# A change to a kernel

A Trainium2 kernel in raw Bass. Each change is traced through the code before it is run; then its result is given, and at the end why.

## The inputs

From the reference program:

~~~python
kernel_name = 'mk_seq_preln_d1_jaxref_r4_84cfb2'
~~~

The reference program's inputs, by name, type and shape:

~~~text
L0_attn_x: float32 [16, 512, 256]
L0_attn_qkv_w: float32 [256, 768]
L0_attn_qkv_b: float32 [768]
L0_attn_proj_w: float32 [256, 256]
L0_attn_proj_b: float32 [256]
L0_attn_norm1_g: float32 [256]
L0_attn_norm1_b: float32 [256]
L0_attn_norm2_g: float32 [256]
L0_attn_norm2_b: float32 [256]
L0_attn_fc1_w: float32 [256, 1024]
L0_attn_fc1_b: float32 [1024]
L0_attn_fc2_w: float32 [1024, 256]
L0_attn_fc2_b: float32 [256]
L0_ffn_alpha: float32 []
L0_ffn_w_gate: float32 [256, 8]
L0_ffn_b_gate: float32 [8]
L0_ffn_W1m: float32 [256, 1024]
L0_ffn_b1m: float32 [1024]
L0_ffn_W2m: float32 [1024, 256]
L0_ffn_b2m: float32 [256]
L0_ffn_W1e: float32 [8, 256, 1024]
L0_ffn_b1e: float32 [8, 1024]
L0_ffn_W2e: float32 [8, 1024, 256]
L0_ffn_b2e: float32 [8, 256]
~~~

## The kernel

This version passes the check below. Parts that the changes do not touch are left out, as marked.

~~~python
from contextlib import ExitStack
import concourse.bass as bass
from concourse import mybir
P = 128
EPS = 1e-5
class Signal:
    def __init__(self, sem, per, unit=1):
        self.sem, self.per, self.unit = sem, per, unit
    def at(self, row, i=0):
        return (row * self.per + i + 1) * self.unit
    def all(self, row):
        return (row + 1) * self.per * self.unit
def build(nc, x, qkv_w, qkv_b, proj_w, proj_b, g1, b1, g2, b2, fc1_w, fc1_b, fc2_w, fc2_b,
# ... lines 14 to 16 left out
    ROWS, T, D = x.shape
    HID = fc1_w.shape[1]
    E = w_gate.shape[1]
    KD, KH, NT = D // P, HID // P, T // P
    HD, RAD = 16, 7
    HS = 4
    QB = P // HS
    NB = T // QB
    KW = 48
    G = 2
    PK = G * KW
    UB = NB // 2
    LEFT = 8
    ZW = LEFT + T + 26
# ... lines 31 to 33 left out
    RING = 4
# ... lines 35 to 44 left out
    with ExitStack() as ctx:
        def sb(name, shape, dt=f32):
            return ctx.enter_context(nc.sbuf_tensor(name, shape, dt))
        def pair(name, shape):
            return [sb(f"{name}_hi", shape, f32r), sb(f"{name}_lo", shape, f32r)]
        def signal(name, per=1, unit=1):
            return Signal(ctx.enter_context(nc.semaphore(f"s_{name}")), per, unit)
# ... lines 52 to 58 left out
        raw = sb("raw", [P, RING, CW])
        wx = pair("wx", [P, RING, CW])
        xin = sb("xin", [P, NT, D])
# ... lines 62 to 66 left out
        zT = pair("zT", [P, KD, ZW])
        z3 = pair("z3", [P, KD, T])
        kT = sb("kT", [P, ZW])
        qm = sb("qm", [P, 2, UB, HS * QB])
        kb = sb("kb", [P, 2, UB, G * KW])
        vs = sb("vs", [P, NT, D])
        tn = vs
        vb = sb("vb", [PK, HS, NT, KD, P])
        pr = sb("pr", [P, 2, UB, G, KW])
        pT = sb("pT", [P, UB, P])
        zf = [pT[:, 4 * c:4 * c + 4, :].rearrange("p b q -> p (b q)") for c in range(KD)]
        smax = sb("smax", [P, 2, UB * G])
        rinv = sb("rinv", [P, 2, UB * G])
        hf = sb("hf", [P, 3, T])
        hr = pair("hr", [P, 2, T])
# ... lines 82 to 88 stand in the diff
        bv = sb("bv", [P, D])
        bproj = sb("bproj", [P, D])
        bfc2 = sb("bfc2", [P, D])
# ... lines 92 to 99 left out
        mv = sb("mv", [P, 3, NT, 2])
        ve = sb("ve", [P, 2 * NT])
        rs = sb("rs", [P, 4 * NT])
# ... lines 103 to 112 left out
        psA = ctx.enter_context(nc.psum_tensor("psA", [P, 4, 512], f32))
# ... lines 114 to 142 left out
        def raw_piece(n):
# ... lines 144 to 147 left out
            v = raw[:, n % RING, 0:width]
            return v.rearrange("p (k n) -> p k n", k=inner) if inner else v
        small_in, rows_in = signal("small_in", 8, 16), signal("rows_in", 7, 16)
        praw = [signal(f"praw{s}", 1, 16) for s in range(RING)]
        eraw = [signal(f"eraw{s}", 2 * NX // RING, 16) for s in range(RING)]
        x_first = [signal(f"x_first{i}", 1, 16) for i in range(NT)]
        xload, store = signal("xload", 1, 16), signal("store", 2, 16)
        consts, zeroed, dzero = signal("consts"), signal("zeroed"), signal("dzero")
        small_ps, small_t = signal("small_ps"), signal("small_t")
        p_hi, p_lo, hbias_s, alpha_s = signal("p_hi"), signal("p_lo"), signal("hbias"), signal("alpha")
        up, gelu, h_hi, h_lo = signal("up"), signal("gelu"), signal("h_hi"), signal("h_lo")
# ... lines 159 to 164 stand in the diff
        vare, rstd = [signal(f"vare{n}", 2) for n in range(3)], [signal(f"rstd{n}", 1 if n == 0 else 2) for n in range(3)]
        tr1, t1_f0, t1_f1, t1_hi, t1_lo = signal("tr1", KD), signal("t1_f0"), signal("t1_f1"), signal("t1_hi", KD), signal("t1_lo", KD)
        qk, kT_s, kb_s, qm_even, qm_odd = signal("qk", 4), signal("kT", KD), signal("kb", 8), signal("qm_even", 8), signal("qm_odd", 8)
        val, vs_s, vb_in = signal("val", 2), signal("vs", 2), signal("vb_in", 12, 16)
        score, masked, smax_s, shifted = signal("score", 8), signal("masked", 8), signal("smax", 4), signal("shifted", 4)
        exped, ssum, rinv_s = signal("exped", 4), signal("ssum", 4), signal("rinv", 4)
        normed, trp, pT_s, av, aT_s = signal("normed", 4), signal("trp", 8), signal("pT", 8), signal("av", 8), signal("aT", 4 * HS)
        tA_hi, tA_lo, proj = signal("tA_hi", KD), signal("tA_lo", KD), signal("proj", 2)
        y_s, yb, x1 = signal("y", NT), signal("yb"), signal("x1", 2)
        tr2, t2_f0, t2_f1, t2_hi, t2_lo = signal("tr2", KD), signal("t2_f0"), signal("t2_f1"), signal("t2_hi", KD), signal("t2_lo", KD)
        sx_s, sxb, x2 = signal("sx"), signal("sxb"), signal("x2", 2)
        tr3, z3_hi, z3_lo = signal("tr3", KD), signal("z3_hi", KD), signal("z3_lo", KD)
        router, lg_s, m8_s, idx_s, tw_s, tanh_s = (signal(n) for n in ("router", "lg", "m8", "idx", "tw", "tanh"))
        gate_s, b1x_in, b2x_in, b2_s = signal("gate", 2), signal("b1x_in", 2, 16), signal("b2x_in", 2, 16), signal("b2", 2)
# ... lines 179 to 184 left out
        def chunk_weights(m):
            if m < KH:
                return ([[w[:, k, m * P:(m + 1) * P] for w in wm1] for k in range(KD)], [w[:, m, :] for w in wm2])
            s = (m - KH) % RING
# ... lines 189 to 199 left out
        def _(sp):
            def weights(a, b):
                for n in range(a, b):
                    s = n % RING
                    if n >= RING:
                        sp.wait_ge(p_lo.sem, split_value(n - RING))
                    sp.dma_start(raw_piece(n), pieces[n][0]).then_inc(praw[s].sem, 16)
            for i in range(NT):
                sp.dma_start(xin[:, i, :], x[0, i * P:(i + 1) * P, :]).then_inc(x_first[i].sem, 16)
# ... lines 209 to 214 left out
            def row(a):
# ... lines 216 to 221 left out
            def windows(t):
                sp.wait_ge(vs_s.sem, vs_s.all(t))
                if t:
                    sp.wait_ge(av.sem, av.all(t - 1))
                for s, key, at, n, tiles, back in (
                        (0, 0, P - LEFT, LEFT, range(1, NT), 1), (0, LEFT, 0, KW - LEFT, range(NT), 0),
                        (1, 0, QB - LEFT, KW, range(NT), 0), (2, 0, 2 * QB - LEFT, KW, range(NT), 0),
                        (3, 0, 3 * QB - LEFT, QB + LEFT, range(NT), 0), (3, QB + LEFT, 0, KW - QB - LEFT, range(0, NT - 1), -1)):
                    for gr in range(G):
                        dst = vb[KW * gr + key:KW * gr + key + n, s, tiles[0]:tiles[-1] + 1, :, 64 * gr:64 * gr + 64]
                        src = vs[at:at + n, tiles[0] - back:tiles[-1] + 1 - back, :].rearrange("p i (c g n) -> p i c g n", c=KD, g=G)[:, :, :, gr, :]
                        sp.dma_start(dst.rearrange("p i c n -> p (i c) n"), src.rearrange("p i c n -> p (i c) n")).then_inc(vb_in.sem, 16)
            def chosen(f, ex):
# ... lines 235 to 238 left out
                for e in range(2):
                    sp.dma_start(b2x[:, e, :], b2e[bass.ds(ex[e], 1), :].to_broadcast([P, D])).then_inc(b2x_in.sem, 16)
                    sp.dma_start(b1x[:, e, :], biases[:, bass.ds(ex[e], 1), :].rearrange("p a c -> p (a c)")).then_inc(b1x_in.sem, 16)
            weights(FIRST, 2 * RING)
            sp.wait_ge(zeroed.sem, 1)
            windows(0)
            weights(2 * RING, NPC)
            for t in range(ROWS + 1):
# ... lines 247 to 249 left out
                    ex = [sp.value_load(idx[0:1, e:e + 1], min_val=0, max_val=E - 1) for e in range(2)]
                loads = 0
                for q, (kind, m) in enumerate(ORDER):
# ... lines 253 to 262 stand in the diff
                            elif f:
                                sp.wait_ge(w_hi.sem, w_hi.at(f - 1, NX - RING + n))
                                sp.wait_ge(w_lo.sem, w_lo.at(f - 1, NX - RING + n))
                            else:
                                sp.wait_ge(p_lo.sem, split_value(NPC - 1))
                            sp.dma_start(raw[:, s, 0:KD * P].rearrange("p (k n) -> p k n", k=KD),
                                         W1e[bass.ds(ex[e], 1), :, c * P:(c + 1) * P].rearrange("a (k p) n -> p (a k) n", p=P)
                                         ).then_inc(eraw[s].sem, 16)
                            sp.dma_start(raw[:, s, KD * P:],
                                         W2e[bass.ds(ex[e], 1), c * P:(c + 1) * P, :].rearrange("a p n -> p (a n)")
                                         ).then_inc(eraw[s].sem, 16)
                            loads += 1
                    if q == SPLIT and t + 1 < ROWS:
                        sp.wait_ge(sx_s.sem, sx_s.at(t))
                        sp.wait_ge(y_s.sem, y_s.all(t))
                        sp.dma_start(xin[:, :, :], x[t + 1, :, :].rearrange("(i p) n -> p i n", p=P)).then_inc(xload.sem, 16)
                if f >= 0:
                    for h in range(2):
                        sp.wait_ge(acc_s.sem, acc_s.at(f, 4 + h))
                        sp.dma_start(out[f, h * T // 2:(h + 1) * T // 2, :].rearrange("(i p) n -> p i n", p=P),
# ... lines 283 to 285 left out
        def _(g):
            made = 0
            def const(ins):
                nonlocal made
                made += 1
                ins.then_inc(consts.sem, 1)
                g.wait_ge(consts.sem, made)
# ... lines 293 to 295 left out
            const(g.affine_select(out=ident[:, :], in_=ident[:, :], compare_op=ALU.not_equal, fill=1.0, base=0,
                                  pattern=[[-1, P]], channel_multiplier=1))
            const(g.memset(band[:, :], 0.0))
            for h in range(HS):
                v = band[QB * h:QB * h + QB, :]
                const(g.affine_select(out=v, in_=v, compare_op=ALU.is_ge, fill=-1e30, base=RAD - LEFT, pattern=[[1, KW]], channel_multiplier=-1))
                const(g.affine_select(out=v, in_=v, compare_op=ALU.is_ge, fill=-1e30, base=LEFT + RAD, pattern=[[-1, KW]], channel_multiplier=1))
            def power(row, n, adds, tiles=range(NT)):
# ... lines 304 to 306 left out
                g.wait_ge(mv_s[n].sem, mv_s[n].at(row, tiles[-1]))
                if n and half:
                    g.wait_ge(rstd[n].sem, rstd[n].at(row, 0))
                elif n == 2 and row + 1 < ROWS:
                    g.wait_ge(rstd[0].sem, rstd[0].at(row))
                elif n == 1 and row:
                    g.wait_ge(rstd[2].sem, rstd[2].all(row - 1))
                elif n == 0 and row:
                    g.wait_ge(rstd[1].sem, rstd[1].all(row - 1))
                for j, (a_, b_) in enumerate(adds):
                    g.tensor_scalar(ve[:, j * NT + lo:j * NT + lo + w], mv[:, n, lo:lo + w, 1], a_, b_, ALU.mult, ALU.add
                                    ).then_inc(vare[n].sem, 1)
                ww = w * len(adds)
                g.wait_ge(vare[n].sem, vare[n].at(row, half) if n else vare[n].at(row - 1, 1))
                if n == 2:
                    g.wait_ge(z_s.sem, z_s.at(row, NT - 1))
                elif n == 1:
                    g.wait_ge(z1_s.sem, z1_s.all(row))
                    if row:
                        g.wait_ge(z_s.sem, z_s.all(row - 1))
# ... lines 327 to 332 stand in the diff
                    g.wait_ge(mv_s[0].sem, mv_s[0].at(0, hi - 1))
                    n = (1 - j) * HALF + h
# ... lines 335 to 351 stand in the diff
                    dst = pieces[n][1]
                    g.wait_ge(p_hi.sem, split_value(n))
                    g.wait_ge(p_lo.sem, split_value(n - 1))
                    g.tensor_tensor(dst[1], raw_piece(n), dst[0].bitcast(f32), ALU.subtract).then_inc(p_lo.sem, 1)
            def split(t, n):
                f, s = t - 1, n % RING
                g.wait_ge(eraw[s].sem, eraw[s].at(f, 2 * (n // RING) + 1))
                if n >= RING:
                    g.wait_ge(down.sem, fc(t, KH + n - RING) + 1)
                elif f:
                    g.wait_ge(down.sem, fc(t - 1, NCH - RING + n) + 1)
                g.tensor_scalar(wx[0][:, s, :], raw[:, s, :], 1.0, 0.0, ALU.mult, ALU.add).then_inc(w_hi.sem, 1)
                g.wait_ge(w_hi.sem, w_hi.at(f, n))
                g.tensor_tensor(wx[1][:, s, :], raw[:, s, :], wx[0][:, s, :].bitcast(f32), ALU.subtract).then_inc(w_lo.sem, 1)
# ... lines 366 to 389 stand in the diff
                g.wait_ge(x1.sem, x1.all(t))
                g.wait_ge(t2_lo.sem, t2_lo.all(t))
                if t > 0:
                    g.wait_ge(acc0.sem, acc0.at(t - 1))
                g.tensor_tensor(sx[:, :, :], xin[:, :, :], y[:, :, :], ALU.add).then_inc(sx_s.sem, 1)
                g.wait_ge(sx_s.sem, sx_s.at(t))
                g.tensor_tensor(sx[:, :, :], sx[:, :, :], bfc2[:, :].unsqueeze(1).to_broadcast([P, NT, D]), ALU.add).then_inc(sxb.sem, 1)
            keys(0, 0)
            weights(4, 8)
            for t in range(ROWS + 1):
                for q in range(NQ + 2):
                    if t > 0 and q < NQ and ORDER[q][0] == "f" and 3 <= ORDER[q][1] < 3 + RING:
                        split(t, ORDER[q][1] - 3)
                    if t > 0 and q >= 2 and ORDER[q - 2][0] == "f" and KH <= ORDER[q - 2][1] < NCH - RING:
                        split(t, ORDER[q - 2][1] - KH + RING)
                    if t == ROWS:
                        continue
                    if q == 2:
# ... lines 408 to 418 stand in the diff
                            weights(13, 17)
                    elif q == SPLIT - 1:
# ... lines 421 to 427 left out
                            power(t, 2, EXTRA[:1], HALVES[h])
                    elif q == SPLIT + 10 and t + 1 < ROWS:
# ... lines 430 to 436 stand in the diff
                v.memset(z, 0.0).then_inc(dzero.sem, 1)
            for i in range(NT):
                v.wait_ge(x_first[i].sem, 16)
                v.bn_stats(st[:, i, :], xin[:, i, :]).then_inc(st_s[0].sem, 1)
                v.wait_ge(st_s[0].sem, st_s[0].at(0, i))
                v.bn_aggr(mv[:, 0, i, :], st[:, i, :]).then_inc(mv_s[0].sem, 1)
            v.wait_ge(small_ps.sem, 1)
            v.tensor_copy(smallT[:, :], psA[:, 0, 0:NSM]).then_inc(small_t.sem, 1)
            for i in range(NT):
                if i % 2 == 0:
                    v.wait_ge(rstd_first.sem, rstd_first.at(0, i * HALF // NT))
                v.tensor_scalar(tn[:, i, :], xin[:, i, :], mv[:, 0, i, 0:1], rs[:, NT + i:NT + i + 1], ALU.subtract, ALU.mult).then_inc(z1_s.sem, 1)
            for n in range(FIRST):
                dst = pieces[n][1]
                v.wait_ge(p_hi.sem, split_value(n))
                v.tensor_tensor(dst[1], raw_piece(n), dst[0].bitcast(f32), ALU.subtract).then_inc(p_lo.sem, 1)
            def stats(row, n, src, tiles=range(NT)):
                for i in tiles:
                    if n == 1 and row:
                        v.wait_ge(mv_s[2].sem, mv_s[2].at(row - 1, i))
                    elif n == 0:
                        v.wait_ge(mv_s[1].sem, mv_s[1].at(row - 1, i))
                    elif n == 2 and row + 1 < ROWS:
                        v.wait_ge(mv_s[0].sem, mv_s[0].at(row + 1, i))
                    v.bn_stats(st[:, i, :], src[:, i, :]).then_inc(st_s[n].sem, 1)
                for i in tiles:
                    v.wait_ge(st_s[n].sem, st_s[n].at(row, i))
                    if n == 1 and i == 0 and row:
                        v.wait_ge(rstd[1].sem, rstd[1].all(row - 1))
                    v.bn_aggr(mv[:, n, i, :], st[:, i, :]).then_inc(mv_s[n].sem, 1)
            def h_low(t, kind, m, q):
                c = fc(t, m) if kind == "f" else mc(t, m)
                v.wait_ge(h_hi.sem, c + 1)
                v.tensor_tensor(hr[1][:, c % 2, :], hf[:, c % 3, :], hr[0][:, c % 2, :].bitcast(f32), ALU.subtract).then_inc(h_lo.sem, 1)
            def gather(t, m):
                f, part = t - 1, m // KH
                for h in range(2):
# ... lines 474 to 484 left out
                    v.scalar_tensor_tensor(sl, psB[:, 2 + h, :], gates[:, part - 1:part] if part else al[:, 1:2], sl, ALU.mult, ALU.add).then_inc(acc_s.sem, 1)
            def gained_low(hi, lo, c, gained):
                v.wait_ge(hi.sem, hi.at(gained, c))
                v.tensor_tensor(zT[1][:, c, LEFT:LEFT + T], zf[c], zT[0][:, c, LEFT:LEFT + T].bitcast(f32), ALU.subtract).then_inc(lo.sem, 1)
            def gained_T(t, tr, f1, hi, lo, bank, gain, bias):
# ... lines 490 to 492 left out
                v.tensor_scalar(zf[1], psA[:, bank, :], smallT[:, gain + 1:gain + 2], smallT[:, bias + 1:bias + 2], ALU.mult, ALU.add).then_inc(f1.sem, 1)
                for c in range(KD):
                    gained_low(hi, lo, c, t)
            def plain_low(t, c, bank, hi, lo, dst, off):
                v.wait_ge(hi.sem, hi.at(t, c))
                v.tensor_tensor(dst[1][:, c, off:off + T], psA[:, bank, :], dst[0][:, c, off:off + T].bitcast(f32), ALU.subtract).then_inc(lo.sem, 1)
            def query_blocks(t, u):
                c, th = divmod(u, 2)
# ... lines 501 to 506 left out
                for s in range(HS):
                    v.tensor_scalar(qm[:, th, :, s * QB:(s + 1) * QB], src, smallT[:, oQK + c:oQK + c + 1], hmask[:, s:s + 1],
                                    ALU.add, ALU.mult).then_inc(qm_even.sem, 1)
            def values(t, n):
                v.wait_ge(val.sem, val.at(t, n))
                v.wait_ge(tr1.sem, tr1.all(t))
                v.tensor_tensor(vs[:, 2 * n:2 * n + 2, :], psA[:, 2 if n else 0, :].rearrange("p (i n) -> p i n", n=D),
                                bv[:, :].unsqueeze(1).to_broadcast([P, 2, D]), ALU.add).then_inc(vs_s.sem, 1)
            def mask(t, u):
                for h in range(2):
# ... lines 517 to 521 left out
                    v.scalar_tensor_tensor(
                        pr[:, u % 2, 4 * h:4 * h + 4, :, :].rearrange("p b g k -> p (b g) k"),
                        psA[:, h, 0:4 * G * KW].rearrange("p (n k) -> p n k", k=KW), HD ** -0.5,
                        band[:, :].unsqueeze(1).to_broadcast([P, 4 * G, KW]), ALU.mult, ALU.add).then_inc(masked.sem, 1)
            def shift(t, u):
                th, s = u % 2, unit_scores(u)
                v.wait_ge(masked.sem, masked.at(t, 2 * u + 1))
                v.tensor_reduce(smax[:, th, :], s, AX.X, ALU.max).then_inc(smax_s.sem, 1)
                v.wait_ge(smax_s.sem, smax_s.at(t, u))
                v.tensor_tensor(s, s, smax[:, th, :].unsqueeze(2).to_broadcast([P, UB * G, KW]), ALU.subtract).then_inc(shifted.sem, 1)
            def normalise(t, u):
                th, s = u % 2, unit_scores(u)
                v.wait_ge(exped.sem, exped.at(t, u))
                v.tensor_reduce(smax[:, th, :], s, AX.X, ALU.add).then_inc(ssum.sem, 1)
                v.wait_ge(ssum.sem, ssum.at(t, u))
                v.reciprocal(rinv[:, th, :], smax[:, th, :]).then_inc(rinv_s.sem, 1)
                v.wait_ge(rinv_s.sem, rinv_s.at(t, u))
                v.tensor_tensor(s, s, rinv[:, th, :].unsqueeze(2).to_broadcast([P, UB * G, KW]), ALU.mult).then_inc(normed.sem, 1)
            def attended(t, u):
                c, th = divmod(u, 2)
                v.wait_ge(av.sem, av.at(t, 2 * u + 1))
                if t:
                    v.wait_ge(tr3.sem, tr3.all(t - 1))
                src = psA[:, 2:4, :].rearrange("p h (b s q) -> p (h b) s q", s=HS, q=QB)
                dst = aT[:, c, th * UB * QB:(th + 1) * UB * QB].rearrange("p (b q) -> p b q", q=QB)
                for s in range(HS):
                    if s:
                        v.wait_ge(aT_s.sem, aT_s.at(t, HS * u + s - 1))
                        v.scalar_tensor_tensor(dst, src[:, :, s, :], hmask[:, s:s + 1], dst, ALU.mult, ALU.add).then_inc(aT_s.sem, 1)
                    else:
                        v.tensor_scalar(dst, src[:, :, s, :], hmask[:, s:s + 1], None, ALU.mult).then_inc(aT_s.sem, 1)
            def attended_low(t, c):
                v.wait_ge(tA_hi.sem, tA_hi.at(t, c))
                v.tensor_tensor(zT[1][:, c, LEFT:LEFT + T], aT[:, c, :], zT[0][:, c, LEFT:LEFT + T].bitcast(f32), ALU.subtract).then_inc(tA_lo.sem, 1)
            def norm2_stats(t):
                for h in range(2):
# ... lines 558 to 560 left out
                    v.tensor_tensor(sl, sl, psA[:, 2 + h, :], ALU.add).then_inc(x1.sem, 1)
                    v.wait_ge(x1.sem, x1.at(t, h))
                    stats(t, 1, y, HALVES[h])
            def norm2_apply(t, h):
                v.wait_ge(rstd[1].sem, rstd[1].at(t, h))
                v.wait_ge(tA_hi.sem, tA_hi.all(t))
                v.wait_ge(tA_lo.sem, tA_lo.all(t))
                for i in HALVES[h]:
                    v.tensor_scalar(tm[:, i, :], y[:, i, :], mv[:, 1, i, 0:1], rs[:, 2 * NT + i:2 * NT + i + 1], ALU.subtract, ALU.mult).then_inc(z_s.sem, 1)
            def norm3_stats(t):
                for h in range(2):
# ... lines 572 to 574 left out
                    v.tensor_tensor(sl, sl, psA[:, 2 + h, :], ALU.add).then_inc(x2.sem, 1)
                    v.wait_ge(x2.sem, x2.at(t, h))
                    stats(t, 2, sx, HALVES[h])
            def norm3_apply(t):
                v.wait_ge(tr2.sem, tr2.all(t))
                for i in range(NT):
                    if i % 2 == 0:
                        v.wait_ge(rstd[2].sem, rstd[2].at(t, i * 2 // NT))
                    v.tensor_scalar(tm[:, i, :], sx[:, i, :], mv[:, 2, i, 0:1], rs[:, 3 * NT + i:3 * NT + i + 1], ALU.subtract, ALU.mult).then_inc(z_s.sem, 1)
# ... lines 584 to 589 stand in the diff
                for i in range(NT):
                    v.tensor_scalar(tn[:, i, :], xin[:, i, :], mv[:, 0, i, 0:1], rs[:, NT + i:NT + i + 1], ALU.subtract, ALU.mult).then_inc(z1_s.sem, 1)
            def choose(t):
                v.wait_ge(router.sem, router.at(t))
                v.scalar_tensor_tensor(lg[:, :], psA[:, 1, 0:E], 1.0 / T, bg[:, :], ALU.mult, ALU.add).then_inc(lg_s.sem, 1)
# ... lines 595 to 597 left out
                if t:
                    v.wait_ge(eraw[RING - 1].sem, eraw[RING - 1].all(t - 1))
                v.max_index(idx[:, :], m8[:, :], lg[:, :]).then_inc(idx_s.sem, 1)
                v.tensor_tensor(tw[:, 0:1], m8[:, 0:1], m8[:, 1:2], ALU.subtract).then_inc(tw_s.sem, 1)
            def route_gates(f):
# ... lines 603 to 605 left out
                for k in range(2):
                    v.tensor_scalar(gates[:, k:k + 1], tw[:, 1:2], al[:, 2 + k:3 + k], al[:, 2:3], ALU.mult, ALU.add).then_inc(gate_s.sem, 1)
            def route_bias(f):
                v.wait_ge(b2x_in.sem, b2x_in.all(f))
                v.wait_ge(gate_s.sem, gate_s.all(f))
                v.scalar_tensor_tensor(b2x[:, 0, :], b2x[:, 0, :], gates[:, 0:1], b2main[:, :], ALU.mult, ALU.add).then_inc(b2_s.sem, 1)
                v.wait_ge(b2_s.sem, b2_s.at(f, 0))
                v.scalar_tensor_tensor(b2x[:, 0, :], b2x[:, 1, :], gates[:, 1:2], b2x[:, 0, :], ALU.mult, ALU.add).then_inc(b2_s.sem, 1)
                v.wait_ge(b2_s.sem, b2_s.all(f))
                v.wait_ge(x2.sem, x2.all(f))
                if f:
# ... lines 617 to 622 stand in the diff
                v.tensor_scalar(hbias[:, c, :], hmask[:, :], smallT[:, oQK + c:oQK + c + 1], None, ALU.mult).then_inc(hbias_s.sem, 1)
            query_blocks(0, 0)
            v.wait_ge(rows_in.sem, rows_in.all(0))
# ... lines 626 to 628 left out
            for k in range(2):
                v.tensor_scalar(al[:, 2 + k:3 + k], al[:, 1:2], k - 0.5, 0.5 - k, ALU.mult, ALU.add).then_inc(alpha_s.sem, 1)
            v.tensor_scalar(b2main[:, :], b2main[:, :], al[:, 1:2], None, ALU.mult).then_inc(alpha_s.sem, 1)
            v.wait_ge(alpha_s.sem, 4)
            for t in range(ROWS + 1):
                f = t - 1
# ... lines 635 to 644 stand in the diff
                        if f >= 0:
                            route_gates(f)
                        if t < ROWS:
                            mask(t, 0)
                            shift(t, 0)
                            values(t, 1)
# ... lines 651 to 691 stand in the diff
                        norm3_stats(t)
                    elif q == SPLIT + 10 and t < ROWS:
                        if t + 1 < ROWS:
# ... lines 695 to 704 left out
        def _(a):
            for n in range(FIRST):
                a.dma_start(raw_piece(n), pieces[n][0]).then_inc(praw[n].sem, 16)
            def weights_high(lo, hi):
                for n in range(lo, hi):
                    a.wait_ge(praw[n % RING].sem, 16 * (n // RING + 1))
                    a.activation(pieces[n][1][0], raw_piece(n), ACT.Copy).then_inc(p_hi.sem, 1)
# ... lines 712 to 718 stand in the diff
                c = fc(t, m) if kind == "f" else mc(t, m)
                if kind == "m":
                    src, func, bias = psA[:, m % 2, :], ACT.Gelu, smallT[:, oF + m:oF + m + 1]
                else:
                    src, func = psB[:, m % 2, :], ACT.Gelu_apprx_tanh
                    bias = smallT[:, oM + m:oM + m + 1] if m < KH else b1x[:, (m - KH) // KH, m % KH:m % KH + 1]
# ... lines 725 to 729 left out
                a.activation(hf[:, c % 3, :], src, func, bias=bias).then_inc(gelu.sem, 1)
# ... lines 731 to 734 left out
            def gained_T(t, tr, f0, f1, hi, bank, gain, bias):
                a.wait_ge(tr.sem, tr.at(t, 0))
                a.activation(zf[0], psA[:, bank, :], ACT.Identity, bias=smallT[:, bias:bias + 1], scale=smallT[:, gain:gain + 1]).then_inc(f0.sem, 1)
                for c in range(KD):
                    a.wait_ge((f1 if c else f0).sem, (f1 if c else f0).at(t))
                    a.activation(zT[0][:, c, LEFT:LEFT + T], zf[c], ACT.Copy).then_inc(hi.sem, 1)
            def keys(t, c):
                j = KD + c
                a.wait_ge(qk.sem, qk.at(t, 2 * c))
                if c:
                    a.wait_ge(kb_s.sem, kb_s.at(t, 3))
                elif t:
                    a.wait_ge(kb_s.sem, kb_s.all(t - 1))
                a.activation(kT[:, LEFT:LEFT + T], psA[:, 2 if c else 0, :], ACT.Identity, bias=smallT[:, oQK + j:oQK + j + 1]).then_inc(kT_s.sem, 1)
            def query_blocks(t, u):
                c, th = divmod(u, 2)
# ... lines 751 to 753 left out
                elif t:
                    a.wait_ge(score.sem, score.at(t - 1, 2 * (u + 2) + 1))
                src = psA[:, 3 if c else 1, th * UB * QB:(th + 1) * UB * QB].rearrange("p (b q) -> p b q", q=QB)
# ... lines 757 to 762 stand in the diff
                a.activation(s, s, ACT.Exp).then_inc(exped.sem, 1)
            def turned(t, u):
                for h in range(2):
                    a.wait_ge(trp.sem, trp.at(t, 2 * u + h))
                    if u:
                        a.wait_ge(av.sem, av.at(t, 2 * (u - 1) + h))
                    else:
                        a.wait_ge(t1_lo.sem, t1_lo.all(t))
                    a.activation(pT[0:PK, 4 * h:4 * h + 4, :].rearrange("p b q -> p (b q)"), psA[0:PK, h, :], ACT.Copy).then_inc(pT_s.sem, 1)
            def attended_high(t, c):
                a.wait_ge(aT_s.sem, aT_s.at(t, 2 * HS * (c + 1) - 1))
# ... lines 774 to 776 left out
                a.activation(zT[0][:, c, LEFT:LEFT + T], aT[:, c, :], ACT.Copy).then_inc(tA_hi.sem, 1)
# ... lines 778 to 783 left out
            for t in range(ROWS + 1):
                f = t - 1
                for q in range(NQ + 2):
                    if q < NQ and there(ORDER[q][0], t):
                        hidden(t, *ORDER[q])
                    if q == 0 and f >= 0:
                        a.wait_ge(tw_s.sem, tw_s.at(f))
                        a.activation(tw[:, 1:2], tw[:, 0:1], ACT.Tanh, scale=0.5).then_inc(tanh_s.sem, 1)
                    if t == ROWS:
                        continue
                    if q == 2:
                        exp(t, 0)
# ... lines 796 to 823 stand in the diff
                        table(ACT.Gelu)
                    elif t == 0 and SPLIT + 2 <= q < SPLIT + 6:
# ... lines 826 to 836 left out
                    elif q == NQ:
# ... lines 838 to 840 left out
                        for c in range(KD):
                            a.wait_ge(tr3.sem, tr3.at(t, c))
                            a.activation(z3[0][:, c, :], psA[:, 2 + c, :], ACT.Identity, accum_out=msum[:, c:c + 1]).then_inc(z3_hi.sem, 1)
        @block.tensor
        def _(pe):
# ... lines 846 to 906 left out
            def scores(t, u):
                th = u % 2
                pe.wait_ge((qm_odd if u % 2 else qm_even).sem, (qm_odd if u % 2 else qm_even).at(t, 4 * (u // 2) + 3))
                pe.wait_ge(kb_s.sem, kb_s.at(t, 2 * u + 1))
                for h in range(2):
                    if u == 0 and h == 0:
                        pe.wait_ge(vs_s.sem, vs_s.at(t, 0))
                    elif u == 0:
                        pe.wait_ge(qm_odd.sem, qm_odd.at(t, 3))
                        if t:
                            pe.wait_ge(lg_s.sem, lg_s.at(t - 1))
                    elif u == 1:
                        pe.wait_ge(masked.sem, masked.at(t, h))
                    else:
                        pe.wait_ge(pT_s.sem, pT_s.at(t, 2 * (u - 2) + h))
                    for j in range(4):
                        b = 4 * h + j
                        last = pe.matmul(psA[:, h, j * PK:(j + 1) * PK], qm[:, th, b, :], kb[:, th, b, :], start=True, stop=True)
                    last.then_inc(score.sem, 1)
            def turn(t, u):
                th = u % 2
                pe.wait_ge(normed.sem, normed.at(t, u))
                for h in range(2):
                    if u < 3:
                        pe.wait_ge(masked.sem, masked.at(t, 2 * (u + 1) + h))
                    else:
                        pe.wait_ge(pT_s.sem, pT_s.at(t, 4 + h))
                    for j in range(4):
                        last = pe.transpose(psA[0:PK, h, j * P:(j + 1) * P], pr[:, th, 4 * h + j, :, :].rearrange("p g k -> p (g k)"), ident[:, :])
                    last.then_inc(trp.sem, 1)
            def attend(t, u):
                c, th = divmod(u, 2)
                if u:
                    pe.wait_ge(aT_s.sem, aT_s.at(t, HS * u - 1))
# ... lines 941 to 945 left out
                for h in range(2):
                    pe.wait_ge(pT_s.sem, pT_s.at(t, 2 * u + h))
                    for j in range(4):
                        last = pe.matmul(psA[:, 2 + h, j * P:(j + 1) * P], vb[:, j, 2 * th + h, c, :], pT[0:PK, 4 * h + j, :], start=True, stop=True)
                    last.then_inc(av.sem, 1)
            def project(t):
                pe.wait_ge(tA_lo.sem, tA_lo.all(t))
                pe.wait_ge(aT_s.sem, aT_s.all(t))
                for h in range(2):
                    for j in range(2):
                        i = 2 * h + j
                        for k in range(KD):
                            last = three(pe, psA[:, 2 + h, j * D:(j + 1) * D], [z[:, k, LEFT + i * P:LEFT + (i + 1) * P] for z in zT],
# ... lines 959 to 963 left out
                    last = pe.matmul(psA[:, 1, 0:E], msum[:, k:k + 1].to_broadcast([P, P]), wg[:, k, :], start=k == 0, stop=k == KD - 1)
                last.then_inc(router.sem, 1)
# ... lines 966 to 972 stand in the diff
            pe.wait_ge(p_hi.sem, split_value(1))
            warm(6)
# ... lines 975 to 981 left out
            for t in range(ROWS + 1):
                f = t - 1
                for q in range(NQ + 2):
# ... lines 985 to 990 left out
                    if q == 0:
                        scores(t, 0)
# ... lines 993 to 995 left out
                    elif q == 1:
                        scores(t, 1)
                    elif q == 2:
                        pe.wait_ge(vs_s.sem, vs_s.all(t))
                        project_qk(t, 1, 1, 2)
                    elif q == 3:
# ... lines 1002 to 1030 stand in the diff
                            transposes(tr2, c, tm, c)
                        if t == 0:
                            pe.wait_ge(p_lo.sem, split_value(12))
# ... lines 1034 to 1047 left out
                    elif q == NQ + 1:
# ... lines 1049 to 1053 left out
                            pe.wait_ge(gelu.sem, mc(t, KH - 1) + 1)
                        route(t)
                        if t == 0:
# ... lines 1057 to 1063 stand in the diff
        'L0_ffn_b2m', 'L0_ffn_W1e', 'L0_ffn_b1e', 'L0_ffn_W2e', 'L0_ffn_b2e']
def kernel(**inputs):
    import numpy as np
# ... lines 1067 to 1081 left out
~~~

## The check

Each version is built for the chip and then run in the instruction-level simulator with its race detector on. The run must end, and the outputs must be finite and agree with the reference within bounds. A version can fail by a data race, a semaphore race, a deadlock, NaN or inf, wrong values, a read of memory that it has not written, or a refusal by the build. The simulator fills memory that was never written with NaN and refuses most reads of bytes that still belong to an earlier tile.

## Change 1, to the kernel above

~~~diff
--- before.py
+++ after.py
@@ -82,7 +82,7 @@
         ident = sb("ident", [P, P])
         band = sb("band", [P, KW])
         hmask = sb("hmask", [P, HS])
-        gmask = sb("gmask", [P, G])
+        nb = sb("nb", [P, NT])
         hbias = sb("hbias", [P, KD, HS])
         one = sb("one", [1, 1])
         nil = sb("nil", [1, 1])
@@ -159,6 +159,7 @@
         down_1, down = signal("down_1"), signal("down")
         w_hi, w_lo = signal("w_hi", NX), signal("w_lo", NX)
         acc_s, acc0 = signal("acc", 6), signal("acc0")
+        nb_s = signal("nb")
         z1_s, z_s = signal("z1", NT), signal("z", 2 * NT)
         st_s, mv_s = [signal(f"st{n}", NT) for n in range(3)], [signal(f"mv{n}", NT) for n in range(3)]
         vare_first, rstd_first = signal("vare_first", 2 * HALF), signal("rstd_first", 2 * HALF)
@@ -253,10 +254,10 @@
                     if kind == "f" and f >= 0:
                         while loads < NX and loads < m + RING + 1:
                             n, s, e, c = loads, loads % RING, loads // KH, loads % KH
-                            if n == RING:
+                            if n == 0:
                                 chosen(f, ex)
-                                if t < ROWS:
-                                    windows(t)
+                            elif n == RING and t < ROWS:
+                                windows(t)
                             if n >= RING:
                                 sp.wait_ge(w_hi.sem, w_hi.at(f, n - RING))
                                 sp.wait_ge(w_lo.sem, w_lo.at(f, n - RING))
@@ -327,6 +328,12 @@
                 elif row:
                     g.wait_ge(y_s.sem, y_s.all(row - 1))
                 g.tensor_tensor(rs[:, to:to + ww], ve[:, lo:lo + ww], mhalf[:, 0:ww], ALU.pow).then_inc(rstd[n].sem, 1)
+            const(g.memset(hmask[:, :], 1.0))
+            for h in range(2):
+                v = hmask[64 * h:64 * h + 64, :]
+                const(g.affine_select(out=v, in_=v, compare_op=ALU.is_ge, fill=0.0, base=0, pattern=[[-HD, HS]], channel_multiplier=1))
+                const(g.affine_select(out=v, in_=v, compare_op=ALU.is_ge, fill=0.0, base=HD - 1, pattern=[[HD, HS]], channel_multiplier=-1))
+            assert made == N_CONST, made
             for j, (a_, b_) in ((1, EXTRA[1]), (0, EXTRA[0])):
                 for h in range(HALF):
                     lo, hi = HALVES[h][0], HALVES[h][-1] + 1
@@ -335,17 +342,8 @@
                     g.tensor_scalar(ve[:, j * NT + lo:j * NT + hi], mv[:, 0, lo:hi, 1], a_, b_, ALU.mult, ALU.add).then_inc(vare_first.sem, 1)
                     g.wait_ge(vare_first.sem, vare_first.at(0, n))
                     g.tensor_tensor(rs[:, j * NT + lo:j * NT + hi], ve[:, j * NT + lo:j * NT + hi], mhalf[:, 0:hi - lo], ALU.pow).then_inc(rstd_first.sem, 1)
-            const(g.memset(hmask[:, :], 1.0))
-            for h in range(2):
-                v = hmask[64 * h:64 * h + 64, :]
-                const(g.affine_select(out=v, in_=v, compare_op=ALU.is_ge, fill=0.0, base=0, pattern=[[-HD, HS]], channel_multiplier=1))
-                const(g.affine_select(out=v, in_=v, compare_op=ALU.is_ge, fill=0.0, base=HD - 1, pattern=[[HD, HS]], channel_multiplier=-1))
-            const(g.memset(gmask[:, :], 1.0))
-            const(g.affine_select(out=gmask[:, 0:1], in_=gmask[:, 0:1], compare_op=ALU.is_ge, fill=0.0, base=63, pattern=[[0, 1]], channel_multiplier=-1))
-            const(g.affine_select(out=gmask[:, 1:2], in_=gmask[:, 1:2], compare_op=ALU.is_ge, fill=0.0, base=-64, pattern=[[0, 1]], channel_multiplier=1))
-            assert made == N_CONST, made
             g.memset(vb[:, :, :, :, :], 0.0).then_inc(zeroed.sem, 1)
-            g.wait_ge(dzero.sem, 6)
+            g.wait_ge(dzero.sem, 7)
             g.wait_ge(rows_in.sem, rows_in.all(0))
             def weights(a, b):
                 for n in range(a, b):
@@ -366,24 +364,17 @@
             def keys(t, c):
                 for th in range(2):
                     u = 2 * c + th
-                    first = kT[:, th * UB * QB:th * UB * QB + 1]
-                    win = bass.AP(first.tensor, first.offset, [first.ap[0], [QB, UB], [1, KW]])
                     g.wait_ge(kT_s.sem, kT_s.at(t, c))
                     if c:
                         g.wait_ge(score.sem, score.at(t, 2 * (u - 2) + 1))
                     elif t:
                         g.wait_ge(score.sem, score.at(t - 1, 2 * (u + 2) + 1))
                     for gr in range(G):
-                        g.tensor_scalar(kb[:, th, :, gr * KW:(gr + 1) * KW], win, gmask[:, gr:gr + 1], None, ALU.mult).then_inc(kb_s.sem, 1)
-            def norm1_y(t):
-                if t:
-                    g.wait_ge(sx_s.sem, sx_s.at(t - 1))
-                if t:
-                    g.wait_ge(rstd[0].sem, rstd[0].at(t - 1))
-                else:
-                    g.wait_ge(rstd_first.sem, rstd_first.all(0))
-                for i in range(NT):
-                    g.tensor_scalar(y[:, i, :], xin[:, i, :], mv[:, 0, i, 0:1], rs[:, i:i + 1], ALU.subtract, ALU.mult).then_inc(y_s.sem, 1)
+                        first = kT[64 * gr:64 * gr + 64, th * UB * QB:th * UB * QB + 1]
+                        win = bass.AP(first.tensor, first.offset, [first.ap[0], [QB, UB], [1, KW]])
+                        g.tensor_scalar(kb[64 * gr:64 * gr + 64, th, :, gr * KW:(gr + 1) * KW], win, 1.0, 0.0, ALU.mult, ALU.add).then_inc(kb_s.sem, 1)
+                        g.wait_ge(kb_s.sem, kb_s.at(t, 2 * u + gr))
+            def norm1_bias(t):
                 g.wait_ge(y_s.sem, y_s.all(t))
                 g.tensor_tensor(y[:, :, :], y[:, :, :], bproj[:, :].unsqueeze(1).to_broadcast([P, NT, D]), ALU.add).then_inc(yb.sem, 1)
             def shortcut(t):
@@ -408,11 +399,11 @@
                         keys(t, 1)
                         if t == 0:
                             weights(8, 10)
-                            norm1_y(0)
+                            norm1_bias(0)
                             weights(10, 13)
-                    elif q == 8 and t:
-                        norm1_y(t)
-                    elif q == 15:
+                    elif q == 7 and t:
+                        norm1_bias(t)
+                    elif q == 14:
                         for h in range(2):
                             power(t, 1, EXTRA[:1], HALVES[h])
                         if t == 0:
@@ -430,7 +421,7 @@
                         keys(t + 1, 0)
         @block.vector
         def _(v):
-            zeros = [kT[:, 0:LEFT], kT[:, LEFT + T:ZW]]
+            zeros = [kT[:, 0:LEFT], kT[:, LEFT + T:ZW], kb[:, :, :, :].rearrange("p h b k -> p (h b k)")]
             for z in zT:
                 zeros += [z[:, :, 0:LEFT].bitcast(f32), z[:, :, LEFT + T:ZW].bitcast(f32)]
             for z in zeros:
@@ -584,6 +575,11 @@
             def norm1_stats(row):
                 v.wait_ge(xload.sem, xload.at(row - 1))
                 stats(row, 0, xin)
+            def shifts(row):
+                v.wait_ge(*((rstd[0].sem, rstd[0].at(row - 1)) if row else (rstd_first.sem, rstd_first.all(0))))
+                if row:
+                    v.wait_ge(y_s.sem, y_s.all(row - 1))
+                v.scalar_tensor_tensor(nb[:, :], mv[:, 0, :, 0], -1.0, rs[:, 0:NT], ALU.mult, ALU.mult).then_inc(nb_s.sem, 1)
             def norm1_z(row):
                 v.wait_ge(rstd[0].sem, rstd[0].at(row - 1))
                 v.wait_ge(vb_in.sem, vb_in.all(row - 1))
@@ -617,6 +613,7 @@
                     v.wait_ge(store.sem, store.all(f - 1))
                 v.tensor_tensor(acc[:, :, :], sx[:, :, :], b2x[:, 0, :].unsqueeze(1).to_broadcast([P, NT, D]), ALU.add).then_inc(acc0.sem, 1)
             gained_T(0, tr1, t1_f1, t1_hi, t1_lo, 1, oG1, oB1)
+            shifts(0)
             v.wait_ge(consts.sem, N_CONST)
             v.wait_ge(small_t.sem, 1)
             for c in range(KD):
@@ -635,10 +632,13 @@
                 for q in range(NQ + 2):
                     if q >= 2 and there(ORDER[q - 2][0], t) and ORDER[q - 2][0] == "f" and ORDER[q - 2][1] % KH == KH - 1:
                         gather(t, ORDER[q - 2][1])
-                    if q == 10 and t < ROWS:
-                        normalise(t, 2)
-                    elif q == 16 and t < ROWS:
-                        norm2_apply(t, 1)
+                    if t < ROWS:
+                        if q == 3:
+                            normalise(t, 0)
+                        elif q == 9:
+                            normalise(t, 2)
+                        elif q == 15:
+                            norm2_apply(t, 1)
                     if q < NQ and there(ORDER[q][0], t):
                         h_low(t, *ORDER[q], q)
                     if q == 0:
@@ -651,41 +651,41 @@
                     elif q == 1 and t < ROWS:
                         mask(t, 1)
                         shift(t, 1)
+                    elif q == 2 and f >= 0:
+                        route_bias(f)
                     elif q == 3 and t < ROWS:
-                        normalise(t, 0)
+                        normalise(t, 1)
                     elif q == 4 and t < ROWS:
                         query_blocks(t, 2)
-                        normalise(t, 1)
-                    elif q == 5 and f >= 0:
-                        route_bias(f)
-                    elif q == 6 and t < ROWS:
+                    elif q == 5 and t < ROWS:
                         mask(t, 2)
                         shift(t, 2)
+                    elif q == 6 and t < ROWS:
+                        attended(t, 0)
                     elif q == 7 and t < ROWS:
-                        attended(t, 0)
-                    elif q == 8 and t < ROWS:
                         mask(t, 3)
                         shift(t, 3)
+                    elif q == 8 and t < ROWS:
+                        attended(t, 1)
                     elif q == 9 and t < ROWS:
-                        attended(t, 1)
+                        attended_low(t, 0)
                     elif q == 10 and t < ROWS:
-                        attended_low(t, 0)
+                        normalise(t, 3)
                     elif q == 11 and t < ROWS:
-                        normalise(t, 3)
+                        attended(t, 2)
                     elif q == 12 and t < ROWS:
-                        attended(t, 2)
-                    elif q == 13 and t < ROWS:
                         attended(t, 3)
                         attended_low(t, 1)
-                    elif q == 15 and t < ROWS:
+                    elif q == 14 and t < ROWS:
                         norm2_stats(t)
                         norm2_apply(t, 0)
-                    elif q == 17 and t < ROWS:
+                    elif q == 16 and t < ROWS:
                         gained_T(t, tr2, t2_f1, t2_hi, t2_lo, 1, oG2, oB2)
                     elif q == SPLIT + 4 and t + 1 < ROWS:
                         norm1_stats(t + 1)
                     elif q == SPLIT + 6 and t + 1 < ROWS:
                         norm1_z(t + 1)
+                        shifts(t + 1)
                     elif q == SPLIT + 8 and t + 1 < ROWS:
                         gained_T(t + 1, tr1, t1_f1, t1_hi, t1_lo, 1, oG1, oB1)
                     elif q == SPLIT + 9 and t < ROWS:
@@ -712,7 +712,7 @@
             weights_high(0, FIRST)
             a.wait_ge(small_t.sem, 1)
             a.wait_ge(consts.sem, 4)
-            a.wait_ge(dzero.sem, 6)
+            a.wait_ge(dzero.sem, 7)
             def table(func):
                 a.activation(nil[:, :], one[:, :], func)
             def hidden(t, kind, m):
@@ -757,6 +757,12 @@
                 for s in range(HS):
                     a.activation(qm[:, th, :, s * QB:(s + 1) * QB], src, ACT.Identity, bias=hbias[:, c, s:s + 1], scale=hmask[:, s:s + 1]
                                  ).then_inc(qm_odd.sem, 1)
+            def norm1_y(t):
+                if t:
+                    a.wait_ge(sx_s.sem, sx_s.at(t - 1))
+                a.wait_ge(nb_s.sem, nb_s.at(t))
+                for i in range(NT):
+                    a.activation(y[:, i, :], xin[:, i, :], ACT.Identity, bias=nb[:, i:i + 1], scale=rs[:, i:i + 1]).then_inc(y_s.sem, 1)
             def exp(t, u):
                 s = unit_scores(u)
                 a.wait_ge(shifted.sem, shifted.at(t, u))
@@ -796,28 +802,30 @@
                         exp(t, 1)
                     elif q == 3:
                         keys(t, 1)
-                    elif q == 5:
+                    elif q == 4:
                         turned(t, 0)
                         query_blocks(t, 3)
-                    elif q == 7:
+                    elif q == 5:
+                        norm1_y(t)
+                    elif q == 6:
                         turned(t, 1)
                         if t == 0:
                             weights_high(8, 12)
-                    elif q == 9:
+                    elif q == 8:
                         exp(t, 2)
                         exp(t, 3)
                         attended_high(t, 0)
                         if t == 0:
                             weights_high(12, 13)
+                    elif q == 10:
+                        turned(t, 2)
                     elif q == 11:
-                        turned(t, 2)
+                        turned(t, 3)
                     elif q == 12:
-                        turned(t, 3)
-                    elif q == 13:
                         attended_high(t, 1)
                         if t == 0:
                             weights_high(13, 17)
-                    elif q == 17:
+                    elif q == 16:
                         a.wait_ge(proj.sem, proj.all(t))
                         gained_T(t, tr2, t2_f0, t2_f1, t2_hi, 0, oG2, oB2)
                     elif q == SPLIT - 1:
@@ -966,7 +974,7 @@
             def warm(n):
                 for _ in range(n):
                     pe.matmul(psB[:, 0, :], wqkv[0][:, 0, 0:P], wqkv[0][:, 0, 0:T], start=True, stop=True)
-            WARM = {1: 10, 4: 14, 5: 5, 6: 3, 8: 4, 9: 10, 10: 6, 11: 3, 12: 4, 13: 14, 15: 14, 17: 8}
+            WARM = {1: 10, 3: 5, 4: 3, 5: 5, 8: 11, 10: 3, 11: 4, 12: 12, 14: 12, 16: 8}
             pe.wait_ge(z1_s.sem, z1_s.all(0))
             for c in range(KD):
                 transposes(tr1, c, tn, c)
@@ -1002,29 +1010,29 @@
                         if t:
                             pe.wait_ge(z3_lo.sem, z3_lo.all(t - 1))
                         project_qk(t, 1, 0, 3)
+                    elif q == 4:
+                        turn(t, 0)
                     elif q == 5:
-                        turn(t, 0)
+                        scores(t, 2)
                     elif q == 6:
-                        scores(t, 2)
-                    elif q == 7:
                         attend(t, 0)
                         turn(t, 1)
+                    elif q == 7:
+                        scores(t, 3)
                     elif q == 8:
-                        scores(t, 3)
-                    elif q == 9:
                         attend(t, 1)
+                    elif q == 10:
+                        turn(t, 2)
                     elif q == 11:
-                        turn(t, 2)
-                    elif q == 12:
                         attend(t, 2)
                         turn(t, 3)
-                    elif q == 13:
+                    elif q == 12:
                         attend(t, 3)
                         if t == 0:
                             pe.wait_ge(p_lo.sem, split_value(4))
-                    elif q == 15:
+                    elif q == 14:
                         project(t)
-                    elif q == 17:
+                    elif q == 16:
                         pe.wait_ge(z_s.sem, z_s.at(t, NT - 1))
                         for c in range(KD):
                             pe.wait_ge(pT_s.sem, pT_s.at(t, 6 + c))
@@ -1057,7 +1065,7 @@
                             pe.wait_ge(p_lo.sem, split_value(NPC - 1))
                     if t == 0 and q in WARM:
                         warm(WARM[q])
-N_CONST = 21
+N_CONST = 18
 _INS = ['L0_attn_x', 'L0_attn_qkv_w', 'L0_attn_qkv_b', 'L0_attn_proj_w', 'L0_attn_proj_b', 'L0_attn_norm1_g',
         'L0_attn_norm1_b', 'L0_attn_norm2_g', 'L0_attn_norm2_b', 'L0_attn_fc1_w', 'L0_attn_fc1_b', 'L0_attn_fc2_w',
         'L0_attn_fc2_b', 'L0_ffn_alpha', 'L0_ffn_w_gate', 'L0_ffn_b_gate', 'L0_ffn_W1m', 'L0_ffn_b1m', 'L0_ffn_W2m',
~~~

### Trace

1. Hunks in order.
   - Buffers: `gmask` [P,2] goes, `nb` [P,4] comes. One new semaphore, `nb_s`.
   - SP: `chosen(f, ex)` moves from `n == RING` to `n == 0`; `windows(t)` stays at `n == RING`.
   - GpSimd preamble: the five `hmask` consts move ahead of the `rstd_first` loop, three `gmask` consts go, and the `dzero` wait goes from 6 to 7.
   - `keys` writes only partitions 64*gr to 64*gr+63 of `kb`. GpSimd `norm1_y` shrinks to `norm1_bias`, moving from q 8 to 7; the power step moves from q 15 to 14.
   - Vector: a memset of all `kb`, new `shifts`, and many slots one earlier; `route_bias` moves from q 5 to 2.
   - ACT: `norm1_y` at q 5, others one earlier.
   - PE: turns, scores, attends, project and tr2 one earlier; new `WARM`. `N_CONST` goes from 21 to 18.

2. Constants. Three `const(...)` calls go and none is added, so 21 - 3 = 18. The assertion follows the `hmask` loop, and the `rstd_first` loop makes no `const` call. Vector waits for `consts` 18 before it reads `hmask` for `hbias`. ACT's wait for 4 is unaffected. The move puts five consts before `rstd_first`, each waiting only on GpSimd's own count, so it only delays.

3. `dzero`. The list holds two `kT` pads, `kb`, and two pads for each of two `zT` halves: 3 + 4 = 7. GpSimd and ACT both wait for 7. All increments come from Vector in order.

4. Does `kb` hold defined bytes where `keys` no longer writes? For gr = 0, partitions 0-63 columns 0-47 are written; for gr = 1, partitions 64-127 columns 48-95. The other two quarters hold the memset's 0.0, which the old mask product also gave. The memset covers 2*8*96 = 1536 elements, every column of the tensor. No later line shown writes the zero quarters. The first GpSimd write follows `g.wait_ge(dzero.sem, 7)`, and PE reads after `kb_s`, so memset, GpSimd write and PE read form a chain.

5. Window operand. `first = kT[64 * gr:64 * gr + 64, ...]` gives a dim 0 of 64 partitions starting at 0 or 64, with later steps of 32 and 1 inside the row. The highest column is 256 + 7*32 + 48 = 528, below ZW = 546. The later dims stay inside one partition's row, as the Trainium skill's SBUF page requires. Source and destination start at the same partition, so each GpSimd core works on its own sixteen.

6. `kb_s` count. Per unit two increments, eight per row. The new wait `kb_s.at(t, 2 * u + gr)` is 8t + 2u + gr + 1, exactly the count after that instruction: 1 for t = 0, u = 0, gr = 0, and 8 for u = 3, gr = 1. It closes.

7. Values of the new y. `shifts` gives (mean * -1) * rs[0:NT]; ACT computes rs*x + nb, which is (x - mean)*rs. The old code used `rs[:, i:i + 1]`, the same columns. The Trainium skill's ScalarE page gives func(scale*in + bias) with per-partition pointers for both, so the operands are legal.

8. Who orders `nb`, `rs`, `mv`, `xin` at t = 0? `shifts(0)` waits `rstd_first.all(0)`, and GpSimd reached that after `mv_s[0]`, so the mean written by `bn_aggr` is complete even though it is on the same engine. ACT waits `nb_s.at(0)` = 1, which carries the `x_first` waits of Vector with it. At row 1, `rstd[0].at(0)` plays the same part and `norm1_stats` waited `xload`.

9. Overwrites on the next row. `nb` is rewritten after `y_s.all(row - 1)`. `rs[0:NT]` is rewritten by `power(row, 0)` after `elif row: g.wait_ge(y_s.sem, y_s.all(row - 1))`; y_s now comes from ACT and follows `nb_s`, so it covers both readers. `mv[:, 0, :, 0]` is now read and rewritten by Vector only. `xin` is reloaded after `sx_s.at(t)` and `y_s.all(t)`.

10. The y buffer changes engine. Before ACT writes row t it waits `sx_s.at(t - 1)`. That GpSimd instruction follows `x1.all` and `t2_lo.all`, so the Vector readers in `norm2_apply` are finished. `norm1_bias` waits `y_s.all(t)`, and its in-place add signals `yb`. The wait before the Vector add into y is in left-out lines 558 to 560, which the change does not touch.

11. Deadlock at t = 0? GpSimd at q 2 runs `keys(0, 1)`, `weights(8, 10)`, `norm1_bias(0)`, `weights(10, 13)`. ACT supplies y at q 5 and pieces 8-11 at q 6, so `weights(8, 10)` already waits past q 5 and the bias adds nothing later. Does ACT up to q 6 need GpSimd beyond `keys(0, 1)`? `turned(0, 0)` needs PE `turn(0)` at q 4, which needs `normed` from Vector q 3, `exped` from ACT q 2 and `shifted` from q 0. `turned(0, 1)` needs `turn(1)`, which needs masked unit 2, hence scores 2 with `kb` from `keys(0, 1)`. Piece 11's load needs `p_lo` of piece 7, made before the loop. Piece 12 (ACT q 8) needs `p_lo` of 8, supplied after q 6. Pieces 13-16 (q 12) need `p_lo` up to 12, from p_hi at q 8. No cycle.

12. Middle slots. Units 2 and 3:
   - PE scores 2 (q 5) waits pT of unit 0, ACT q 4.
   - Vector mask 2 is at q 5; PE attend 0 and turn 1 at q 6.
   - ACT turned 1 at q 6 needs attend 0, issued before turn 1.
   - Scores 3 at q 7, mask 3 at q 7, attend 1 at q 8.
   - exp 2 and 3 at ACT q 8, normalise 2 at Vector q 9 and 3 at q 10; turn 2 at q 10.
   - attend 2 then turn 3 at q 11, attend 3 at q 12.

   Every producer stands at the same slot or before. Where the slots are equal, as with `attended_high(t, 0)` waiting for Vector's attended 1 at q 8, ACT's hidden step precedes the wait.

13. Early Vector blocks come before `h_low`. At q 3 the wait is `exped` unit 0 (ACT q 2); at q 9 `exped` unit 2 (ACT q 8); at q 15 `rstd[1].at(t, 1)` from GpSimd q 14. PE's hidden work is in left-out lines 985 to 990, at the head of the slot. None of the three producers needs the `h_low` being held back.

14. PSUM banks. Turns and scores share banks 0 and 1 under `masked` and `pT_s` waits tied to unit indices, not q. tr2 waits `pT_s.at(t, 6 + c)`. Attend 0 against the key and query reads of banks 2 and 3 rests on left-out lines 941 to 945, unchanged. `zf` overlays `pT`, and ACT waits `proj.all(t)`. `smax` half 0 is reused at q 5, after normalise 0 at q 3. `warm` writes psB bank 0 only at t = 0, before any hidden chunk.

15. `route_bias` at q 2. It needs `b2x_in.all(f)`; SP issues `chosen` at n = 0, before the raw loads and before `windows(t)`. `store.all(f - 1)` belongs to a DMA issued at the end of the previous t. Both n = 0 and n = RING occur in the first f slot's `while` (0 to 4), so `chosen` merely precedes the raw loads. Its own waits are in left-out lines 235 to 238. Its e loop does not disturb the caller's e. At t = ROWS, `chosen` still runs and `windows` does not.

16. GpSimd q 14: its split waits a down product that PE issues at the head of q 14, then `power` needs `mv_s[1]` from Vector q 14, which needs proj and yb. No loop back.

17. Weighing: no fault follows from the printed lines. The riskiest new access is ACT's read of `rs`, `nb` and `xin`, closed by `a.wait_ge(nb_s.sem, nb_s.at(t))` and, for reuse, by the `y_s` waits. The residual risk is the unseen waits of `chosen`. The forecast is a pass.

Verdict before the run: it passes the check (chance of passing: 86 in 100).

### Result

The version passed the check. It also gave the right result on a Trainium2 chip.

## Why change 1 passed

A near version failed with a data race:

~~~text
RaceCondition: Serialization hazard (Pool instruction with Q7 core 4 reading SBUF partitions 64-79 then Pool instruction with Q7 core 0 reading SBUF partitions 64-79): the earlier instruction is Pool instruction #31 and engine Pool is only synchronized with Pool instructions through #30 when the current instruction issues; two Q7 cores both reading, or both writing, the same 16 SBUF partitions at the same time can corrupt data and hang the Pool engine (seen on trn2 hardware). Make the Pool engine wait for the earlier instruction's completion before it issues the current one.
Earlier instruction:
[cut]
~~~

From that version to this one:

~~~diff
--- before.py
+++ after.py
@@ -374,4 +374,5 @@
                         win = bass.AP(first.tensor, first.offset, [first.ap[0], [QB, UB], [1, KW]])
                         g.tensor_scalar(kb[64 * gr:64 * gr + 64, th, :, gr * KW:(gr + 1) * KW], win, 1.0, 0.0, ALU.mult, ALU.add).then_inc(kb_s.sem, 1)
+                        g.wait_ge(kb_s.sem, kb_s.at(t, 2 * u + gr))
             def norm1_bias(t):
                 g.wait_ge(y_s.sem, y_s.all(t))
~~~

The place most easily broken is `keys`. The mask product is gone, and each group now reads and writes 64 partitions, starting at 0 for `gr` = 0 and at 64 for `gr` = 1. In a Pool compute instruction the Q7 cores are counted from the operand's start partition. In the `gr` = 1 instruction core 0 therefore serves partitions 64-79, which core 4 serves in a full-width instruction starting at 0.

The line that keeps this right is `g.wait_ge(kb_s.sem, kb_s.at(t, 2 * u + gr))`. After `gr` = 0 it holds Pool until that instruction has completed on all cores, and with it the work each core had before it. After `gr` = 1 it holds back whatever Pool instruction follows.

The near version lacked only that wait. Its message names core 4 and then core 0 reading 64-79, with Pool synchronised only through #30 while the earlier instruction is #31. The later one is likely a `gr` = 1 `tensor_scalar`. The earlier one is likely a full-width Pool read issued before the pair, since `gr` = 0 reads only partitions 0-63. The text that would identify #31 is cut. The rule against two cores on the same 16 partitions comes from the message. The passing version also ran correctly on the chip; no chip run of the near version is shown.

The trace in hindsight. The forecast was right, but the trace missed why the added wait matters. Step 5 is false: "each GpSimd core works on its own sixteen". With start 64, core 0 works on 64-79, the partitions core 4 has in a full-width instruction.

Step 6 counted the wait correctly (1 for the first instruction, 8 for the last of row 0) but gave it no hazard to close. Step 17 is false in "The riskiest new access is ACT's read": the run of the near version puts the risk in the `kb` instructions.

The counts 18, 7 and 1536 recompute. In step 5, 528 is the exclusive end of the window, so the highest column read is 527; either is below 546. Steps 10, 13, 14 and 15 rest partly on left-out lines; the pass leaves no fault from them in the run that was made.

To carry over. When a full-width Pool instruction is split by partition range, count the Q7 cores from each operand's start partition.
